# A change to a kernel

A Trainium2 kernel in raw Bass. Each change is traced through the code before it is run; then its result is given, and at the end why.

## The inputs

From the reference program:

~~~python
kernel_name = 'mk_decoder_preln_d1_seqx_r8_bbc4b0'
~~~

The reference program's inputs, by name, type and shape:

~~~text
x: float32 [4, 256, 256]
ctx_2048: float32 [4, 256, 256]
L0_attn_Wq: float32 [256, 2048]
L0_attn_Wk: float32 [256, 2048]
L0_attn_Wv: float32 [256, 2048]
L0_attn_Wo: float32 [2048, 256]
L0_attn_bo: float32 [256]
L0_ffn_gate_weight: float32 [64, 256]
L0_ffn_Wg: float32 [64, 176, 256]
L0_ffn_Wu: float32 [64, 176, 256]
L0_ffn_Wd: float32 [64, 256, 176]
L0_ffn_Sg: float32 [352, 256]
L0_ffn_Su: float32 [352, 256]
L0_ffn_Sd: float32 [256, 352]
~~~

## The kernel

This version passes the check below. Parts that the changes do not touch are left out, as marked.

~~~python
from contextlib import ExitStack
import concourse.bass as bass
from concourse import mybir
ALU = mybir.AluOpType
ACT = mybir.ActivationFunctionType
AX = mybir.AxisListType
F32 = mybir.dt.float32
F32R = mybir.dt.float32r
BF16 = mybir.dt.bfloat16
I32 = mybir.dt.int32
U32 = mybir.dt.uint32
P = 128
QUAD = 32
ALL = slice(None)
BANK = 512
EPS = 1e-5
FLOOR = 1e-6
B, S, D = 4, 256, 256
T = B * S
TILES = T // P
KT = D // P
INNER = 2048
HEAD = 64
GROUP = 512
GROUPS = INNER // GROUP
PAIRS = GROUP // P
TB = S // P
XH = 8
XD = D // XH
XSCALE = 1.0 / float(XD) ** 0.5
E = 64
NG = 8
TOPG = 3
TOPK = 6
CAP = 96
M = 176
MH = M // 2
MHP = 96
MS = 352
MSP = MS // MH
RING = 8
PRING = 4
PAD_E = E + RING
Y_ROWS = T * TOPK
VALS = 6
PAD_V = PAD_E + CAP // VALS
class Chain:
    def __init__(self, eng, sem):
        self.eng, self.sem, self.n, self.off = eng, sem, 0, None
    def link(self, ins):
        ins.then_inc(self.sem, 1)
        self.n += 1
        self.eng.wait_ge(self.sem, self.n if self.off is None else self.off + self.n)
    def enter(self, i, first, per):
        self.off, self.per = (i - first) * per, per
    def leave(self, turns):
        self.off = None
        self.n += (turns - 1) * self.per
def at_least(eng, sem, value):
    if not isinstance(value, int) or value > 0:
        eng.wait_ge(sem, value)
def one(t, i):
    if isinstance(i, int):
        return t[:, i, :]
    return t[:, bass.ds(i, 1), :].rearrange("p a n -> p (a n)")
def col(t, i):
    return t[:, i:i + 1] if isinstance(i, int) else t[:, bass.ds(i, 1)]
def decoder_layer(nc, x_in, ctx_in, wq_in, wk_in, wv_in, wo_in, bo_in, gate_in, wgu_in, wd_in, sgu_in, sd_in, out):
    ctx = ExitStack()
    with ctx:
        def sb(name, shape, dt=F32):
            return ctx.enter_context(nc.sbuf_tensor(name, shape, dt))
        def sem(name):
            return ctx.enter_context(nc.semaphore(name))
        h_rows = nc.dram_tensor("h_rows", (T, D), F32, kind="Internal").ap()
        y_rows = nc.dram_tensor("y_rows", (Y_ROWS + E, D), F32, kind="Internal").ap()
        ps = ctx.enter_context(nc.psum_tensor("ps", [P, 8, BANK], F32))
# ... lines 78 to 82 left out
        iota_c = sb("iota_c", [P, CAP], BF16)
        zeros = sb("zeros", [P, TOPK * D // 2])
        slot_is_own = sb("slot_is_own", [CAP, 1])
        slot_is_last = sb("slot_is_last", [CAP, 1])
        dst_base = sb("dst_base", [CAP, PAD_E])
        eps_t = sb("eps_t", [P, 1])
        bo_row = sb("bo_row", [1, D])
        x_s = sb("x_s", [P, TILES, D])
        xn_s = sb("xn_s", [P, TILES, D])
        stats = sb("stats", [P, TILES, 6])
        mv = sb("mv", [P, TILES, 2])
        std = sb("std", [P, TILES])
        rstd = sb("rstd", [P, TILES])
        ctx_s = sb("ctx_s", [P, B, KT * D])
        gate_s = sb("gate_s", [P, KT, E])
        sgu_s = sb("sgu_s", [P, KT, 2 * MS])
        sd_s = sb("sd_s", [MHP, MSP, D])
        wgu_s = sb("wgu_s", [P, RING, KT * 2 * M])
        wd_s = sb("wd_s", [MHP, RING, 2 * D])
        slot_of = sb("slot_of", [P, TILES, PAD_E])
        vals = sb("vals", [P, TILES, PAD_V, VALS], BF16)
        sh_h = sb("sh_h", [P, 2, MSP, MHP])
        he = sb("he", [CAP, 2, 2, MHP])
        attention_memory = ExitStack()
        ctx.enter_context(attention_memory)
        def sa(name, shape, dt=F32):
            return attention_memory.enter_context(nc.sbuf_tensor(name, shape, dt))
        PART = KT * GROUP
        w_raw = sa("w_raw", [P, 4, PART])
        w_hi = sa("w_hi", [P, 4, PART], F32R)
        w_lo = sa("w_lo", [P, 4, PART], F32R)
        xT_hi = sa("xT_hi", [P, KT, T], F32R)
# ... lines 115 to 141 left out
        g8 = sb("g8", [P, TILES, 8])
        gi8 = sb("gi8", [P, TILES, 8], U32)
        gif = sb("gif", [P, TILES, 8])
        gm = sb("gm", [P, TILES, NG])
        gt = sb("gt", [P, TILES, NG])
        v8 = sb("v8", [P, TILES, 8])
        i8 = sb("i8", [P, TILES, 8], U32)
        i8f = sb("i8f", [P, TILES, 8])
        hT_j = sb("hT_j", [P, 2, KT, P])
        sh_s = sb("sh_s", [P, 2, MS])
        sh_T = sb("sh_T", [MHP, 2, MSP, P])
        ohs = sb("ohs", [P, RING, TILES, CAP], BF16)
        row_of = sb("row_of", [CAP, 1])
        dst_f = sb("dst_f", [CAP, PAD_E])
        src_now = sb("src_now", [CAP, RING], I32)
        dst_now = sb("dst_now", [CAP, RING], I32)
        w_sum = sb("w_sum", [CAP, 1])
        tab = sb("tab", [CAP, VALS])
        w_slot = sb("w_slot", [CAP, PAD_E])
        xe = sb("xe", [CAP, RING, D])
        oe = sb("oe", [CAP, RING, D])
        xeT = sb("xeT", [P, 2, KT, CAP])
        he_a = sb("he_a", [CAP, 2, M])
        heT = sb("heT", [MHP, 2, 2, CAP])
        y_t = [sb(f"y_t{i}", [P, TOPK * D]) for i in range(2)]
        ysum = sb("ysum", [P, 2, D])
        over_s = sb("over_s", [E, D])
        names = """x_loaded bo_loaded ctx_loaded gate_loaded sgu_loaded sd_loaded
            consts zeros_ready y_zeroed dve_step pool_step act_step
            var_ready std_ready xn_ready xT_made xT_moved bo_spread bo_added
# ... lines 172 to 175 left out
            hT_staged sh_gu_made sh_silu sh_mult shT_made shT_moved sh_made sh_added
            vals_ready oh_ready tab_made tab_moved xeT_made xeT_moved gu_made silu_done he_ready heT_made heT_moved
            oe_made oe_moved over_made out_ready out_stored over_loaded""".split()
        s = {n: sem(n) for n in names}
        wgu_loaded = [sem(f"wgu_loaded{i}") for i in range(RING)]
        wd_loaded = [sem(f"wd_loaded{i}") for i in range(RING)]
        gathered = [sem(f"gathered{i}") for i in range(RING)]
        scattered = [sem(f"scattered{i}") for i in range(RING)]
        y_loaded = [sem(f"y_loaded{i}") for i in range(2)]
        w_loaded = [sem(f"w_loaded{n}") for n in "qkvo"]
        block = ctx.enter_context(nc.Block())
        TURNS = E // RING
        PJ = [0, 1]
        KV = 2
        HO = 4
        AT = 6
        AO = 7
        SB = [0, 1, 2, 3]
        TB_ = 4
        AV = [5, 6]
        VT = 7
        PROJ = [("q", h, p) for h in range(2) for p in range(PAIRS)]
        PROJ += [(what, b, t) for b in range(B) for what in "kv" for t in range(TB)]
        NPROJ = len(PROJ)
        NQ = 2 * PAIRS
        WQ, WK, WV, WO = range(4)
        def w_split(g, part):
            return g * 4 + part + 1
        def part_free(eng, g, part):
            if part == WQ:
                at_least(eng, s["projected"], (g - 1) * NPROJ + NQ)
            elif part in (WK, WV):
                at_least(eng, s["projected"], g * NPROJ)
            else:
                at_least(eng, s["attn_made"], g * B * TB)
        @block.sync
        def _(sp):
# ... lines 213 to 215 left out
            def load_group(g):
                cols = slice(g * GROUP, (g + 1) * GROUP) if isinstance(g, int) else bass.ds(g * GROUP, GROUP)
                for part, src in enumerate((wq_in, wk_in, wv_in)):
                    at_least(sp, s["w_lo_ready"], w_split(g - 1, part))
                    sp.dma_start(w_raw[:, part, :].rearrange("p (k n) -> p k n", k=KT),
                                 src[:, cols].rearrange("(k p) n -> p k n", p=P)).then_inc(w_loaded[part], 16)
                at_least(sp, s["w_lo_ready"], w_split(g - 1, WO))
                sp.dma_start(w_raw[:, WO, :].rearrange("p (k n) -> p k n", k=PAIRS),
                             wo_in[cols, :].rearrange("(k p) n -> p k n", p=P)).then_inc(w_loaded[WO], 16)
# ... lines 225 to 232 left out
            for j in range(TILES):
                for i in range(2):
                    rows = P * TOPK // 2
                    sp.dma_start(y_rows[(2 * j + i) * rows:(2 * j + i + 1) * rows, :].rearrange("(p k) n -> p (k n)", p=P),
                                 zeros[:, :]).then_inc(s["y_zeroed"], 16)
            def load_expert(e, turn, i, before):
                if before:
                    sp.wait_ge(s["gu_made"], e - RING + 1)
                sp.dma_start(wgu_s[:, i, :], wgu_in[e] if isinstance(e, int) else
                             wgu_in[bass.ds(e, 1)].rearrange("a p n -> (a p) n")).then_inc(wgu_loaded[i], 16)
                if before:
                    sp.wait_ge(s["oe_made"], e - RING + 1)
                sp.dma_start(wd_s[0:MH, i, :], wd_in[e] if isinstance(e, int) else
                             wd_in[bass.ds(e, 1)].rearrange("a p n -> (a p) n")).then_inc(wd_loaded[i], 16)
            for i in range(RING):
                load_expert(i, 0, i, False)
# ... lines 249 to 259 left out
            for j in range(TILES):
                if j >= 2:
                    sp.wait_ge(s["out_ready"], j - 1)
                sp.dma_start(y_t[j % 2][:, :], y_rows[j * P * TOPK:(j + 1) * P * TOPK, :].rearrange(
                    "(p k) n -> p (k n)", k=TOPK)).then_inc(y_loaded[j % 2], 16)
                if j >= 1:
                    sp.wait_ge(s["out_ready"], j)
# ... lines 267 to 271 left out
        def _(pool):
# ... lines 273 to 281 left out
            def split(g, part):
                pool.wait_ge(s["w_hi_ready"], w_split(g, part))
                pool.tensor_tensor(w_lo[:, part, :], w_raw[:, part, :], w_hi[:, part, :].bitcast(F32),
                                   ALU.subtract).then_inc(s["w_lo_ready"], 1)
# ... lines 286 to 298 left out
            pool.iota(iota_c[:, :], pattern=[[1, CAP]], base=0, channel_multiplier=0,
                      allow_small_or_imprecise_dtypes=True).then_inc(s["consts"], 1)
            link(pool.memset(slot_is_own[:, :], 1.0))
            pool.affine_select(out=slot_is_own[:, :], in_=slot_is_own[:, :], compare_op=ALU.not_equal, fill=0.0,
                               base=-(CAP - 1), pattern=[[0, 1]], channel_multiplier=1).then_inc(s["consts"], 1)
            link(pool.memset(slot_is_last[:, :], 1.0))
            pool.affine_select(out=slot_is_last[:, :], in_=slot_is_last[:, :], compare_op=ALU.is_equal, fill=0.0,
                               base=-(CAP - 1), pattern=[[0, 1]], channel_multiplier=1).then_inc(s["consts"], 1)
            link(pool.iota(dst_base[:, :], pattern=[[1, PAD_E]], base=Y_ROWS, channel_multiplier=0,
                           allow_small_or_imprecise_dtypes=True))
            pool.affine_select(out=dst_base[:, :], in_=dst_base[:, :], compare_op=ALU.is_equal, fill=-1.0,
                               base=-(CAP - 1), pattern=[[0, PAD_E]], channel_multiplier=1).then_inc(s["consts"], 1)
            link(pool.memset(vals[:, :, :, :], 0.0))
            pool.iota(vals[:, :, 0:E, 0], pattern=[[0, TILES], [0, E]], base=0, channel_multiplier=1,
                      allow_small_or_imprecise_dtypes=True).then_inc(s["consts"], 1)
            pool.iota(vals[:, :, 0:E, 1], pattern=[[P, TILES], [0, E]], base=0, channel_multiplier=0,
                      allow_small_or_imprecise_dtypes=True).then_inc(s["consts"], 1)
            pool.memset(slot_of[:, :, :], -1.0).then_inc(s["consts"], 1)
            with pool.Fori(1, GROUPS) as g:
                for part in range(4):
                    split(g, part)
            def cross(b):
                at_least(pool, s["s_made"], b * XH)
                at_least(pool, s["vT_made"], b)
                pool.wait_ge(s["ctx_loaded"], 16)
                pool.wait_ge(s["attn_added"], GROUPS * B)
                pool.tensor_copy(ctx_b[:, :, :].rearrange("p k n -> p (k n)"), one(ctx_s, b)).then_inc(s["ctx_staged"], 1)
                for h in range(XH):
                    pool.wait_ge(s["rcp_done"], b * XH + h + 1)
                    i = h % PRING
                    inverse = prs[:, i, :].rearrange("p (m a) -> p m a", a=1).broadcast_to([P, 2, D])
                    pool.tensor_tensor(p_s[:, i, :, :], p_s[:, i, :, :], inverse, ALU.mult).then_inc(s["p_normed"], 1)
            cross(0)
            with pool.Fori(1, B) as b:
                cross(b)
            def stage_tokens(j0):
                for i in range(2):
                    at_least(pool, s["sh_gu_made"], j0 + i - 1)
                    pool.wait_ge(s["xT_moved"], TILES)
                    src = (xnT[:, :, (j0 + i) * P:(j0 + i + 1) * P] if isinstance(j0, int)
                           else xnT[:, :, bass.ds((j0 + i) * P, P)])
                    pool.tensor_copy(hT_j[:, i, :, :], src).then_inc(s["hT_staged"], 1)
            stage_tokens(0)
            with pool.Fori(1, TILES // 2) as half:
                stage_tokens(half * 2)
            bound = pool.alloc_register()
            def gather(e, turn, i):
                pool.wait_ge(s["tab_moved"], e + 1)
                at_least(pool, s["xeT_made"], e - RING + 1)
                pool.wait_ge(s["h_stored"], 16 * TILES)
                pool.reg_add(bound, pool.zero_reg, T - 1)
                pool.indirect_dma_start(xe[:, i, :], None, h_rows, bass.IndirectOffsetOnAxis(ap=src_now[:, i:i + 1], axis=0),
                                        bounds_check=bound, oob_is_err=False).then_inc(gathered[i], 16)
            def scatter(e, i):
                pool.wait_ge(s["oe_moved"], e + 1)
                pool.wait_ge(s["y_zeroed"], 32 * TILES)
                pool.reg_add(bound, pool.zero_reg, Y_ROWS + E - 1)
                pool.indirect_dma_start(y_rows, bass.IndirectOffsetOnAxis(ap=dst_now[:, i:i + 1], axis=0), oe[:, i, :], None,
                                        bounds_check=bound, oob_is_err=False).then_inc(scattered[i], 16)
            for e in range(RING):
                gather(e, 0, e)
            def turn(r, last=False):
                for i in range(RING):
                    scatter(r * RING + i, i)
                    if not last:
                        gather(r * RING + i + RING, r + 1, i)
            turn(0)
            with pool.Fori(1, TURNS - 1) as r:
                turn(r)
            turn(TURNS - 1, True)
        @block.scalar
        def _(act):
            def root(n):
                act.wait_ge(s["var_ready"], n)
                nc.scalar.activation(std[:, :], mv[:, :, 1], ACT.Sqrt, bias=eps_t[:, 0:1]).then_inc(s["std_ready"], 1)
            def move_transposed(first, to):
                for c in range(TILES // 2):
                    act.wait_ge(s["xT_made"], first + c + 1)
                    nc.scalar.copy(to[:, :, 2 * c * P:(2 * c + 2) * P].rearrange("p k (i n) -> p k i n", i=2),
                                   ps[:, c, :].rearrange("p (i k n) -> p k i n", i=2, k=KT)).then_inc(s["xT_moved"], 1)
            def split(g, part):
                act.wait_ge(w_loaded[part], g * 16 + 16)
                part_free(act, g, part)
                nc.scalar.copy(w_hi[:, part, :], w_raw[:, part, :]).then_inc(s["w_hi_ready"], 1)
# ... lines 383 to 386 left out
            def high_heads(N, t):
                act.wait_ge(s["aT_made"], N * TB + t + 1)
                at_least(act, s["attn_made"], (N - 1) * TB + t + 1)
                nc.scalar.copy(aT_hi[:, :, t * P:(t + 1) * P],
                               ps[:, AT, :].rearrange("p (a n) -> p a n", a=PAIRS)).then_inc(s["aT_hi_ready"], 1)
            def move_projection(g, n):
# ... lines 393 to 405 left out
                ins.then_inc(s["proj_moved"], 1)
            def attend(g, first=False, last=False):
                for n in range(NPROJ):
                    move_projection(g, n)
                    if n in (2, 3) and not first:
                        high_heads(g * B - 1, n - 2)
                    if n == NQ - 1:
                        for part in (WK, WV, WO):
                            split(g, part)
                    if n >= NQ + 2 * TB and (n - NQ) % (2 * TB) >= TB:
                        high_heads(g * B + (n - NQ) // (2 * TB) - 1, (n - NQ) % TB)
                    if n == NQ + 4 * TB - 1 and not last:
                        split(g + 1, WQ)
# ... lines 419 to 425 left out
            def cross(b):
                act.wait_ge(s["vT_made"], b + 1)
                at_least(act, s["av_made"], b * XH)
                nc.scalar.copy(vT_s[:, :, :], ps[:, VT, :].rearrange("p (k n) -> p k n", k=KT)).then_inc(s["vT_moved"], 1)
                for h in range(XH):
                    act.wait_ge(s["max_ready"], b * XH + h + 1)
                    at_least(act, s["t_made"], b * XH + h - PRING + 1)
                    for m in range(2):
                        ins = nc.scalar.activation(p_s[:, h % PRING, m, :], ps[:, SB[h % 4], m * D:(m + 1) * D], ACT.Exp,
                                                   bias=nmx[:, h % PRING, m:m + 1], scale=XSCALE,
                                                   accum_out=psm[:, h % PRING, m:m + 1])
                    ins.then_inc(s["exp_done"], 1)
# ... lines 438 to 444 left out
            def shared(j0):
                for i in range(2):
                    act.wait_ge(s["sh_gu_made"], j0 + i + 1)
                    at_least(act, s["sh_mult"], j0 + i - 1)
                    nc.scalar.activation(sh_s[:, i, :], ps[:, 0, 0:MS], ACT.Silu).then_inc(s["sh_silu"], 1)
                    act.wait_ge(s["shT_made"], j0 + i + 1)
                    at_least(act, s["sh_made"], j0 + i - 1)
                    nc.scalar.copy(sh_T[:, i, :, :], ps[0:MHP, 2, :].rearrange("p (k n) -> p k n", k=MSP)).then_inc(s["shT_moved"], 1)
# ... lines 453 to 457 left out
            def silu(e, i):
                act.wait_ge(s["gu_made"], e + 1)
                at_least(act, s["he_ready"], e - 1)
                nc.scalar.activation(he_a[:, i % 2, :], ps[0:CAP, i % 2, 0:M], ACT.Silu).then_inc(s["silu_done"], 1)
            def move_heT(e, i):
                act.wait_ge(s["heT_made"], e + 1)
                at_least(act, s["oe_made"], e - 1)
                nc.scalar.copy(heT[:, i % 2, :, :], ps[0:MHP, 3, 0:2 * CAP].rearrange("p (k n) -> p k n", k=2)).then_inc(s["heT_moved"], 1)
            def move_oe(e, turn, i):
                act.wait_ge(s["oe_made"], e + 1)
                if not isinstance(turn, int) or turn > 0:
                    act.wait_ge(scattered[i], turn * 16)
                nc.scalar.copy(dst_now[:, i:i + 1], col(dst_f, e))
                nc.scalar.mul(oe[:, i, :], ps[0:CAP, 4 + i % 2, 0:D], col(w_slot, e)).then_inc(s["oe_moved"], 1)
            silu(0, 0)
            silu(1, 1)
            move_heT(0, 0)
            def turn(r, last=False):
                for i in range(RING):
                    e = r * RING + i
                    if not last or i < RING - 2:
                        silu(e + 2, i)
                    if not last or i < RING - 1:
                        move_heT(e + 1, i + 1)
                    move_oe(e, r, i)
# ... lines 483 to 487 left out
        def _(dve):
            chain = Chain(dve, s["dve_step"])
            link = chain.link
            def flat(t):
                return t[:, :, :].rearrange("p a n -> p (a n)")
# ... lines 493 to 518 left out
            nc.vector.tensor_tensor(x_s[:, :, :], x_s[:, :, :],
                                    ps[:, 7, 0:D].rearrange("p (a n) -> p a n", a=1).broadcast_to([P, TILES, D]),
                                    ALU.add).then_inc(s["bo_added"], 1)
            dve.wait_ge(s["bo_added"], 1)
            def lay_kv(N):
                dve.wait_ge(s["kv_made"], N + 1)
                at_least(dve, s["heads_made"], N * TB)
                kv = ps[:, KV:KV + 2, :].rearrange("p a (c n) -> p (a c) n", c=2)
                for h in range(2):
                    r = slice(h * HEAD, (h + 1) * HEAD)
                    ins = nc.vector.tensor_copy(kv_s[r, :, h, :], kv[r, :, h * (HEAD + 1):(h + 1) * (HEAD + 1)])
                ins.then_inc(s["kv_laid"], 1)
# ... lines 531 to 544 left out
            def low_heads(N, t):
                dve.wait_ge(s["aT_hi_ready"], N * TB + t + 1)
                cols = slice(t * P, (t + 1) * P)
                nc.vector.tensor_tensor(aT_lo[:, :, cols], ps[:, AT, :].rearrange("p (a n) -> p a n", a=PAIRS),
                                        aT_hi[:, :, cols].bitcast(F32), ALU.subtract).then_inc(s["aT_lo_ready"], 1)
            def add_attention(N, b):
                dve.wait_ge(s["attn_made"], (N + 1) * TB)
                xs = x_s[:, 2 * b:2 * b + 2, :].rearrange("p a n -> p (a n)")
                at_least(dve, s["attn_added"], N)
                nc.vector.tensor_tensor(xs, xs, ps[:, AO, :], ALU.add).then_inc(s["attn_added"], 1)
            def finish(N, b, lay_next):
                for t in range(TB):
                    norm_heads(N, t)
                for t in range(TB):
                    low_heads(N, t)
                if lay_next:
                    lay_kv(N + 1)
                add_attention(N, b)
            def attend(g, first=False):
                if not first:
                    finish(g * B - 1, B - 1, False)
                lay_kv(g * B)
                for b in range(B - 1):
                    finish(g * B + b, b, True)
# ... lines 569 to 574 left out
            def add_cross(b, half):
                dve.wait_ge(s["av_made"], b * XH + 4 * half + 4)
                dve.wait_ge(s["q_ready"], b + 1)
                xs = one(x_s, b * 2 + half)
                nc.vector.tensor_tensor(xs, xs, ps[:, AV[half], 0:D], ALU.add).then_inc(s["av_added"], 1)
            def cross(b):
                at_least(dve, s["s_made"], b * XH)
# ... lines 582 to 586 left out
                for h in range(XH + 3):
                    if h < XH:
# ... lines 589 to 593 left out
                        nc.vector.tensor_scalar(nmx[:, h % PRING, :], mx[:, h % PRING, :], -XSCALE, None,
                                                ALU.mult).then_inc(s["max_ready"], 1)
                    if 1 <= h <= XH:
                        i = (h - 1) % PRING
# ... lines 598 to 619 left out
            def spread(t):
                return t.rearrange("p (j a) -> p j a", a=1).broadcast_to(wide)
# ... lines 622 to 637 left out
            for n in range(TOPG):
                chosen = gif[:, :, n:n + 1].broadcast_to([P, TILES, NG])
                link(nc.vector.tensor_tensor((gt if n else gm)[:, :, :], groups, chosen, ALU.is_equal))
                if n:
                    link(nc.vector.tensor_tensor(gm[:, :, :], gm[:, :, :], gt[:, :, :], ALU.add))
            link(nc.vector.tensor_tensor(flat(tmp).rearrange("p (c n) -> p c n", n=E // NG),
                                         flat(sc).rearrange("p (c n) -> p c n", n=E // NG),
                                         flat(gm).rearrange("p (c a) -> p c a", a=1).broadcast_to([P, TILES * NG, E // NG]),
                                         ALU.mult))
            for j in range(TILES):
                ins = nc.vector.max(v8[:, j, :], tmp[:, j, :])
# ... lines 649 to 653 left out
            experts = iota_e[:, :].rearrange("p (a n) -> p a n", a=1).broadcast_to(wide)
            for n in range(TOPK):
                chosen = i8f[:, :, n:n + 1].broadcast_to(wide)
                if n == 0:
                    link(nc.vector.tensor_tensor(rank1[:, :, :], experts, chosen, ALU.is_equal))
                    continue
                link(nc.vector.tensor_tensor(oh[:, :, :], experts, chosen, ALU.is_equal))
                link(nc.vector.scalar_tensor_tensor(out=rank1[:, :, :], in0=oh[:, :, :], scalar=float(n + 1),
                                                    in1=rank1[:, :, :], op0=ALU.mult, op1=ALU.add))
            nc.vector.tensor_scalar(mask_b[:, :, :], rank1[:, :, :], 0.0, None, ALU.is_gt).then_inc(s["mask_ready"], 1)
            link(nc.vector.tensor_scalar(mask[:, :, :], rank1[:, :, :], 0.0, None, ALU.is_gt))
            link(nc.vector.tensor_tensor(w_te[:, :, :], tmp[:, :, :], mask[:, :, :], ALU.mult))
            nc.vector.tensor_copy(vals[:, :, 0:E, 2], rank1[:, :, :])
            link(nc.vector.tensor_copy(vals[:, :, 0:E, 3], w_te[:, :, :]))
# ... lines 668 to 671 left out
            dve.wait_ge(s["pos_made"], 1)
            link(nc.vector.tensor_scalar(cnt1[:, :], ps[:, 6, 0:E], -1.0, None, ALU.add))
            link(nc.vector.tensor_copy(flat(pos), ps[:, 5, :]))
            last_one = cnt1[:, :].rearrange("p (a n) -> p a n", a=1).broadcast_to(wide)
            link(nc.vector.tensor_tensor(ra[:, :, :], pos[:, :, :], last_one, ALU.is_equal))
            link(nc.vector.scalar_tensor_tensor(out=rb[:, :, :], in0=pos[:, :, :], scalar=float(CAP - 1), in1=ra[:, :, :],
                                                op0=ALU.is_lt, op1=ALU.max))
            link(nc.vector.tensor_tensor(rb[:, :, :], rb[:, :, :], mask[:, :, :], ALU.mult))
            link(nc.vector.tensor_scalar(ra[:, :, :], pos[:, :, :], float(CAP - 1), 1.0, ALU.min, ALU.add))
            link(nc.vector.tensor_tensor(ra[:, :, :], ra[:, :, :], rb[:, :, :], ALU.mult))
            link(nc.vector.tensor_scalar(slot_of[:, :, 0:E], ra[:, :, :], -1.0, None, ALU.add))
            nc.vector.scalar_tensor_tensor(out=w_over[:, :, :], in0=pos[:, :, :], scalar=float(CAP - 1),
                                           in1=w_te[:, :, :], op0=ALU.is_ge, op1=ALU.mult).then_inc(s["over_ready"], 1)
            def one_hot(e, i):
                at_least(dve, s["tab_made"], e - RING + 1)
                slots = (slot_of[:, :, e:e + 1] if isinstance(e, int) else slot_of[:, :, bass.ds(e, 1)])
                nc.vector.tensor_tensor(ohs[:, i % RING, :, :], slots.broadcast_to([P, TILES, CAP]),
                                        iota_c[:, :].rearrange("p (a n) -> p a n", a=1).broadcast_to([P, TILES, CAP]),
                                        ALU.is_equal).then_inc(s["oh_ready"], 1)
            def tables(e, i):
                dve.wait_ge(s["tab_made"], e + 1)
                at_least(dve, s["xeT_made"], e - RING + 1)
                link(nc.vector.tensor_copy(tab[:, :], ps[0:CAP, 6, 0:VALS]))
                link(nc.vector.tensor_tensor(src_now[:, i:i + 1], tab[:, 0:1], tab[:, 1:2], ALU.add))
                link(nc.vector.tensor_reduce(w_sum[:, :], tab[:, 3:6], AX.X, ALU.add))
                nc.vector.tensor_scalar(col(w_slot, e), w_sum[:, :], slot_is_own[:, 0:1], slot_is_last[:, 0:1],
                                        ALU.mult, ALU.add)
                link(nc.vector.scalar_tensor_tensor(out=row_of[:, :], in0=src_now[:, i:i + 1], scalar=float(TOPK),
                                                    in1=tab[:, 2:3], op0=ALU.mult, op1=ALU.add))
                nc.vector.tensor_scalar(col(dst_f, e), row_of[:, :], slot_is_own[:, 0:1], col(dst_base, e),
                                        ALU.mult, ALU.add).then_inc(s["tab_moved"], 1)
            def move_xeT(e, i):
                dve.wait_ge(s["xeT_made"], e + 1)
                at_least(dve, s["gu_made"], e - 1)
                nc.vector.tensor_copy(xeT[:, i % 2, :, :].rearrange("p k n -> p (k n)"),
                                      ps[:, 2, 0:KT * CAP]).then_inc(s["xeT_moved"], 1)
            def mult(e, i):
                dve.wait_ge(s["silu_done"], e + 1)
                at_least(dve, s["heT_made"], e - 1)
                nc.vector.tensor_tensor(he[:, i % 2, :, 0:MH], he_a[:, i % 2, :].rearrange("p (k n) -> p k n", k=2),
                                        ps[0:CAP, i % 2, M:2 * M].rearrange("p (k n) -> p k n", k=2),
                                        ALU.mult).then_inc(s["he_ready"], 1)
            def shared(j0):
                for i in range(2):
                    dve.wait_ge(s["sh_silu"], j0 + i + 1)
                    at_least(dve, s["shT_made"], j0 + i - 1)
                    nc.vector.tensor_tensor(sh_h[:, i, :, 0:MH], sh_s[:, i, :].rearrange("p (k n) -> p k n", k=MSP),
                                            ps[:, 1, 0:MS].rearrange("p (k n) -> p k n", k=MSP), ALU.mult).then_inc(s["sh_mult"], 1)
                    dve.wait_ge(s["sh_made"], j0 + i + 1)
                    xs = one(x_s, j0 + i)
                    nc.vector.tensor_tensor(xs, xs, ps[:, 3, 0:D], ALU.add).then_inc(s["sh_added"], 1)
            shared(0)
            with dve.Fori(1, TILES // 2) as half:
                shared(half * 2)
            dve.wait_ge(s["dve_step"], chain.n)
            def next_tables(first, end):
                for e in range(first, end):
                    one_hot(e + 1, e + 1)
                    tables(e, e)
            one_hot(0, 0)
            next_tables(0, RING // 2)
            move_xeT(0, 0)
            move_xeT(1, 1)
            mult(0, 0)
            next_tables(RING // 2, RING // 2 + 2)
            move_xeT(2, 0)
            mult(1, 1)
            next_tables(RING // 2 + 2, RING)
            def turn(r, last=False):
                for i in range(RING):
                    e = r * RING + i
                    if not last or i < RING - 2:
                        mult(e + 2, i)
                    if not last or i < RING - 3:
                        move_xeT(e + 3, i + 3)
                    if not last:
                        tables(e + RING, i)
                        one_hot(e + RING + 1, i + 1)
            before = chain.n
            turn(0)
            with dve.Fori(1, TURNS - 1) as r:
                chain.enter(r, 1, chain.n - before)
                turn(r)
            chain.leave(TURNS - 2)
            turn(TURNS - 1, True)
            dve.wait_ge(s["sh_added"], TILES)
            for j in range(TILES):
                dve.wait_ge(y_loaded[j % 2], 16 * (j // 2 + 1))
                link(nc.vector.tensor_reduce(ysum[:, j % 2, :], y_t[j % 2][:, :].rearrange("p (k n) -> p n k", k=TOPK), AX.X, ALU.add))
                link(nc.vector.tensor_tensor(x_s[:, j, :], x_s[:, j, :], ysum[:, j % 2, :], ALU.add))
                dve.wait_ge(s["over_made"], j + 1)
                nc.vector.tensor_tensor(x_s[:, j, :], x_s[:, j, :], ps[:, j % 4, 0:D], ALU.add).then_inc(s["out_ready"], 1)
        @block.tensor
        def _(pe):
            def transpose_all(first, ready):
                pe.wait_ge(s["xn_ready"], ready)
                for c in range(TILES // 2):
                    for i in range(2):
                        for k in range(KT):
                            q = i * KT + k
                            ins = pe.transpose(ps[:, c, q * P:(q + 1) * P], xn_s[:, 2 * c + i, k * P:(k + 1) * P], ident[:, :])
                    ins.then_inc(s["xT_made"], 1)
# ... lines 774 to 779 left out
            def exact(bank, pairs):
                n = 0
                for (l_hi, l_lo), (r_hi, r_lo) in pairs:
                    for lhsT, rhs in ((l_hi, r_hi), (l_hi, r_lo), (l_lo, r_hi)):
                        ins = pe.matmul(bank, lhsT, rhs, start=(n == 0), stop=(n == 3 * len(pairs) - 1))
                        n += 1
                return ins
            def parts(hi, lo, *at):
                return hi[at], lo[at]
            def project(g, n):
                what, b, t = PROJ[n]
# ... lines 791 to 796 left out
                for k in range(KT):
                    if what == "q":
                        lhsT = parts(w_hi, w_lo, ALL, WQ, slice(k * GROUP + t * P, k * GROUP + (t + 1) * P))
                        rhs = parts(xT_hi, xT_lo, ALL, k, slice(b * GROUP, (b + 1) * GROUP))
                    else:
                        lhsT = parts(xT_hi, xT_lo, ALL, k, slice((TB * b + t) * P, (TB * b + t + 1) * P))
                        rhs = parts(w_hi, w_lo, ALL, WK if what == "k" else WV, slice(k * GROUP, (k + 1) * GROUP))
                    pairs.append((lhsT, rhs))
                exact(ps[:, PJ[n % 2], :], pairs).then_inc(s["projected"], 1)
            def keys_values(g, b):
                pe.wait_ge(s["proj_moved"], g * NPROJ + NQ + (b + 1) * 2 * TB)
                at_least(pe, s["kv_laid"], g * B + b)
                for p in range(PAIRS):
                    for t in range(TB):
                        ins = pe.matmul(ps[:, KV + p // 2, (p % 2) * D:(p % 2) * D + 2 * (HEAD + 1)],
                                        k_s[:, t, p * P:(p + 1) * P], v_s[:, t, 2 * p:2 * p + 2, :].rearrange("p a n -> p (a n)"),
                                        start=(t == 0), stop=(t == TB - 1))
                ins.then_inc(s["kv_made"], 1)
            def heads(N, b, t):
                if t == 0:
                    pe.wait_ge(s["kv_laid"], N + 1)
                at_least(pe, s["heads_normed"], N * TB + t)
                for p in range(PAIRS):
                    w = 2 * (HEAD + 1)
                    ins = pe.matmul(ps[:, HO + p // 2, (p % 2) * w:(p % 2 + 1) * w], qT[:, p, (b * TB + t) * P:(b * TB + t + 1) * P],
                                    kv_s[:, p, :, :].rearrange("p a n -> p (a n)"), start=True, stop=True)
                ins.then_inc(s["heads_made"], 1)
            def transpose_heads(N, t):
                pe.wait_ge(s["heads_normed"], N * TB + t + 1)
                at_least(pe, s["aT_lo_ready"], N * TB + t)
                for p in range(PAIRS):
                    ins = pe.transpose(ps[:, AT, p * P:(p + 1) * P], a_s[:, t, 2 * p:2 * p + 2, :].rearrange("p a n -> p (a n)"),
                                       ident[:, :])
                ins.then_inc(s["aT_made"], 1)
            def attention_out(g, N, b, t):
                pe.wait_ge(s["aT_lo_ready"], N * TB + t + 1)
                if t == 0:
                    at_least(pe, s["attn_added"], N)
                    if b == 0:
                        pe.wait_ge(s["w_lo_ready"], w_split(g, WO))
                exact(ps[:, AO, t * D:(t + 1) * D],
                      [(parts(aT_hi, aT_lo, ALL, p, slice(t * P, (t + 1) * P)),
                        parts(w_hi, w_lo, ALL, WO, slice(p * D, (p + 1) * D))) for p in range(PAIRS)]).then_inc(s["attn_made"], 1)
            def attend(g, first=False):
                N, b = g * B - 1, B - 1
# ... lines 842 to 853 left out
                for b in range(B - 1):
                    N = g * B + b
# ... lines 856 to 928 left out
            for j in range(TILES):
                for i in range(j + 1):
                    pe.matmul(ps[:, 5, j * E:(j + 1) * E], (before_b if i == j else ones_b)[:, :], mask_b[:, i, :],
                              start=(i == 0), stop=(i == j))
            for i in range(TILES):
# ... lines 934 to 941 left out
            def shared(j0):
                for i in range(2):
                    pe.wait_ge(s["hT_staged"], j0 + i + 1)
                    at_least(pe, s["sh_mult"], j0 + i)
                    for half in range(2):
                        for k in range(KT):
                            ins = pe.matmul(ps[:, half, 0:MS], hT_j[:, i, k, :], sgu_s[:, k, half * MS:(half + 1) * MS],
                                            start=(k == 0), stop=(k == KT - 1))
                    ins.then_inc(s["sh_gu_made"], 1)
                    pe.wait_ge(s["sh_mult"], j0 + i + 1)
                    at_least(pe, s["shT_moved"], j0 + i)
                    for k in range(MSP):
                        ins = pe.transpose(ps[0:MHP, 2, k * P:(k + 1) * P], sh_h[:, i, k, :], ident[:, :])
                    ins.then_inc(s["shT_made"], 1)
                    pe.wait_ge(s["shT_moved"], j0 + i + 1)
                    at_least(pe, s["sh_added"], j0 + i)
                    for k in range(MSP):
                        ins = pe.matmul(ps[:, 3, 0:D], sh_T[:, i, k, :], sd_s[:, k, :], start=(k == 0), stop=(k == MSP - 1))
                    ins.then_inc(s["sh_made"], 1)
            shared(0)
            with pe.Fori(1, TILES // 2) as half:
                shared(half * 2)
            pe.wait_ge(s["sh_added"], TILES)
            pe.wait_ge(s["overT_moved"], 1)
            pe.wait_ge(s["vals_ready"], 1)
            WIDE = CAP // VALS
            def table(e, i):
                pe.wait_ge(s["oh_ready"], e + 1)
                at_least(pe, s["tab_moved"], e)
                for j in range(TILES):
                    v = vals[:, j, e:e + WIDE, :] if isinstance(e, int) else vals[:, j, bass.ds(e, WIDE), :]
                    ins = pe.matmul(ps[0:CAP, 6, 0:WIDE * VALS], ohs[:, i % RING, j, :], v.rearrange("p a n -> p (a n)"), start=(j == 0), stop=(j == TILES - 1))
                ins.then_inc(s["tab_made"], 1)
            def transpose_tokens(e, turn, i):
                pe.wait_ge(gathered[i % RING], turn * 16 + 16)
                at_least(pe, s["xeT_moved"], e)
                for k in range(KT):
                    ins = pe.transpose(ps[:, 2, k * CAP:(k + 1) * CAP], xe[:, i % RING, k * P:(k + 1) * P], ident[0:CAP, 0:CAP])
                ins.then_inc(s["xeT_made"], 1)
            def gate_up(e, turn, i):
                pe.wait_ge(wgu_loaded[i % RING], turn * 16 + 16)
                pe.wait_ge(s["xeT_moved"], e + 1)
                at_least(pe, s["he_ready"], e - 1)
                for k in range(KT):
                    ins = pe.matmul(ps[0:CAP, i % 2, 0:2 * M], xeT[:, i % 2, k, :], wgu_s[:, i % RING, k * 2 * M:(k + 1) * 2 * M],
                                    start=(k == 0), stop=(k == KT - 1))
                ins.then_inc(s["gu_made"], 1)
            def transpose_hidden(e, i):
                pe.wait_ge(s["he_ready"], e + 1)
                at_least(pe, s["heT_moved"], e)
                for k in range(2):
                    ins = pe.transpose(ps[0:MHP, 3, k * CAP:(k + 1) * CAP], he[:, i % 2, k, :], ident[0:CAP, 0:CAP])
                ins.then_inc(s["heT_made"], 1)
            def down(e, turn, i):
                pe.wait_ge(wd_loaded[i % RING], turn * 16 + 16)
                pe.wait_ge(s["heT_moved"], e + 1)
                at_least(pe, s["oe_moved"], e - 1)
                for k in range(2):
                    ins = pe.matmul(ps[0:CAP, 4 + i % 2, 0:D], heT[:, i % 2, k, :], wd_s[:, i % RING, k * D:(k + 1) * D],
                                    start=(k == 0), stop=(k == 1))
                ins.then_inc(s["oe_made"], 1)
            for e in range(RING // 2):
                table(e, e)
            transpose_tokens(0, 0, 0)
            transpose_tokens(1, 0, 1)
            gate_up(0, 0, 0)
            for e in range(RING // 2, RING // 2 + 2):
                table(e, e)
            transpose_tokens(2, 0, 2)
            gate_up(1, 0, 1)
            transpose_hidden(0, 0)
            for e in range(RING // 2 + 2, RING):
                table(e, e)
            def turn(r, last=False):
                for i in range(RING):
                    e = r * RING + i
                    if not last or i < RING - 2:
                        gate_up(e + 2, r + (i + 2) // RING, i + 2)
                    if not last or i < RING - 1:
                        transpose_hidden(e + 1, i + 1)
                    down(e, r, i)
                    if not last or i < RING - 3:
                        transpose_tokens(e + 3, r + (i + 3) // RING, i + 3)
                    if not last:
                        table(e + RING, i)
            turn(0)
            with pe.Fori(1, TURNS - 1) as r:
                turn(r)
            turn(TURNS - 1, True)
            pe.wait_ge(s["over_loaded"], 16)
            pe.wait_ge(s["oe_moved"], E)
            for j in range(TILES):
                at_least(pe, s["out_ready"], j - 3)
                pe.matmul(ps[:, j % 4, 0:D], w_overT[:, j * P:(j + 1) * P], over_s[:, :], start=True, stop=True).then_inc(s["over_made"], 1)
def kernel(x, ctx_2048, L0_attn_Wq, L0_attn_Wk, L0_attn_Wv, L0_attn_Wo, L0_attn_bo, L0_ffn_gate_weight,
           L0_ffn_Wg, L0_ffn_Wu, L0_ffn_Wd, L0_ffn_Sg, L0_ffn_Su, L0_ffn_Sd):
    import numpy as np
    import concourse.bacc as bacc
    from concourse.bass_utils import run_bass_kernel_spmd
    def by_rows(w):
        return np.ascontiguousarray(np.asarray(w).T.reshape(KT, P, -1).transpose(1, 0, 2))
    gu = np.concatenate([np.asarray(L0_ffn_Wg), np.asarray(L0_ffn_Wu)], axis=1)
    arrays = {
# ... lines 1045 to 1059 left out
    args = [nc.dram_tensor(k, v.shape, mybir.dt.from_np(v.dtype), kind="ExternalInput").ap() for k, v in arrays.items()]
    args.append(nc.dram_tensor("out", (T, D), F32, kind="ExternalOutput").ap())
    decoder_layer(nc, *args)
    r = run_bass_kernel_spmd(nc, [arrays], core_ids=[0])
    return r.results[0]["out"].reshape(B, S, D)
~~~

## The check

Each version is built for the chip and then run in the instruction-level simulator with its race detector on. The run must end, and the outputs must be finite and agree with the reference within bounds. A version can fail by a data race, a semaphore race, a deadlock, NaN or inf, wrong values, a read of memory that it has not written, or a refusal by the build. The simulator fills memory that was never written with NaN and refuses most reads of bytes that still belong to an earlier tile.

## Change 1, to the kernel above

~~~diff
--- before.py
+++ after.py
@@ -99,7 +99,7 @@
         sd_s = sb("sd_s", [MHP, MSP, D])
         wgu_s = sb("wgu_s", [P, RING, KT * 2 * M])
         wd_s = sb("wd_s", [MHP, RING, 2 * D])
-        slot_of = sb("slot_of", [P, TILES, PAD_E])
+        slot_of = sb("slot_of", [P, TILES, PAD_E], BF16)
         vals = sb("vals", [P, TILES, PAD_V, VALS], BF16)
         sh_h = sb("sh_h", [P, 2, MSP, MHP])
         he = sb("he", [CAP, 2, 2, MHP])
@@ -151,12 +151,12 @@
         sh_s = sb("sh_s", [P, 2, MS])
         sh_T = sb("sh_T", [MHP, 2, MSP, P])
         ohs = sb("ohs", [P, RING, TILES, CAP], BF16)
-        row_of = sb("row_of", [CAP, 1])
+        row_of = sb("row_of", [CAP, 2])
         dst_f = sb("dst_f", [CAP, PAD_E])
         src_now = sb("src_now", [CAP, RING], I32)
         dst_now = sb("dst_now", [CAP, RING], I32)
-        w_sum = sb("w_sum", [CAP, 1])
-        tab = sb("tab", [CAP, VALS])
+        w_sum = sb("w_sum", [CAP, 2])
+        tab = sb("tab", [CAP, 2, VALS])
         w_slot = sb("w_slot", [CAP, PAD_E])
         xe = sb("xe", [CAP, RING, D])
         oe = sb("oe", [CAP, RING, D])
@@ -185,6 +185,8 @@
         w_loaded = [sem(f"w_loaded{n}") for n in "qkvo"]
         block = ctx.enter_context(nc.Block())
         TURNS = E // RING
+        WIDE = CAP // VALS
+        TAB = 4
         PJ = [0, 1]
         KV = 2
         HO = 4
@@ -343,7 +345,7 @@
                 stage_tokens(half * 2)
             bound = pool.alloc_register()
             def gather(e, turn, i):
-                pool.wait_ge(s["tab_moved"], e + 1)
+                pool.wait_ge(s["tab_moved"], turn * (RING // 2) + i // 2 + 1)
                 at_least(pool, s["xeT_made"], e - RING + 1)
                 pool.wait_ge(s["h_stored"], 16 * TILES)
                 pool.reg_add(bound, pool.zero_reg, T - 1)
@@ -689,17 +691,20 @@
                                         iota_c[:, :].rearrange("p (a n) -> p a n", a=1).broadcast_to([P, TILES, CAP]),
                                         ALU.is_equal).then_inc(s["oh_ready"], 1)
             def tables(e, i):
-                dve.wait_ge(s["tab_made"], e + 1)
-                at_least(dve, s["xeT_made"], e - RING + 1)
-                link(nc.vector.tensor_copy(tab[:, :], ps[0:CAP, 6, 0:VALS]))
-                link(nc.vector.tensor_tensor(src_now[:, i:i + 1], tab[:, 0:1], tab[:, 1:2], ALU.add))
-                link(nc.vector.tensor_reduce(w_sum[:, :], tab[:, 3:6], AX.X, ALU.add))
-                nc.vector.tensor_scalar(col(w_slot, e), w_sum[:, :], slot_is_own[:, 0:1], slot_is_last[:, 0:1],
+                dve.wait_ge(s["tab_made"], e + 2)
+                at_least(dve, s["xeT_made"], e - RING + 2)
+                two = slice(e, e + 2) if isinstance(e, int) else bass.ds(e, 2)
+                q = i % TAB * WIDE * VALS
+                link(nc.vector.tensor_copy(tab[:, :, :], ps[0:CAP, 6, q:q + 2 * WIDE * VALS].rearrange(
+                    "p (a n) -> p a n", a=2)[:, :, 0:VALS]))
+                link(nc.vector.tensor_tensor(src_now[:, i:i + 2], tab[:, :, 0], tab[:, :, 1], ALU.add))
+                link(nc.vector.tensor_reduce(w_sum[:, :], tab[:, :, 3:6], AX.X, ALU.add))
+                nc.vector.tensor_scalar(w_slot[:, two], w_sum[:, :], slot_is_own[:, 0:1], slot_is_last[:, 0:1],
                                         ALU.mult, ALU.add)
-                link(nc.vector.scalar_tensor_tensor(out=row_of[:, :], in0=src_now[:, i:i + 1], scalar=float(TOPK),
-                                                    in1=tab[:, 2:3], op0=ALU.mult, op1=ALU.add))
-                nc.vector.tensor_scalar(col(dst_f, e), row_of[:, :], slot_is_own[:, 0:1], col(dst_base, e),
-                                        ALU.mult, ALU.add).then_inc(s["tab_moved"], 1)
+                link(nc.vector.scalar_tensor_tensor(out=row_of[:, :], in0=src_now[:, i:i + 2], scalar=float(TOPK),
+                                                    in1=tab[:, :, 2], op0=ALU.mult, op1=ALU.add))
+                nc.vector.scalar_tensor_tensor(out=dst_f[:, two], in0=row_of[:, :], scalar=slot_is_own[:, 0:1],
+                                               in1=dst_base[:, two], op0=ALU.mult, op1=ALU.add).then_inc(s["tab_moved"], 1)
             def move_xeT(e, i):
                 dve.wait_ge(s["xeT_made"], e + 1)
                 at_least(dve, s["gu_made"], e - 1)
@@ -725,8 +730,9 @@
                 shared(half * 2)
             dve.wait_ge(s["dve_step"], chain.n)
             def next_tables(first, end):
-                for e in range(first, end):
+                for e in range(first, end, 2):
                     one_hot(e + 1, e + 1)
+                    one_hot(e + 2, e + 2)
                     tables(e, e)
             one_hot(0, 0)
             next_tables(0, RING // 2)
@@ -745,7 +751,8 @@
                     if not last or i < RING - 3:
                         move_xeT(e + 3, i + 3)
                     if not last:
-                        tables(e + RING, i)
+                        if i % 2 == 1:
+                            tables(e + RING - 1, i - 1)
                         one_hot(e + RING + 1, i + 1)
             before = chain.n
             turn(0)
@@ -964,66 +971,82 @@
             pe.wait_ge(s["sh_added"], TILES)
             pe.wait_ge(s["overT_moved"], 1)
             pe.wait_ge(s["vals_ready"], 1)
-            WIDE = CAP // VALS
-            def table(e, i):
-                pe.wait_ge(s["oh_ready"], e + 1)
-                at_least(pe, s["tab_moved"], e)
-                for j in range(TILES):
+            def table(e, i, turn, parts=range(TILES)):
+                for j in parts:
+                    if j == 0:
+                        pe.wait_ge(s["oh_ready"], e + 1)
+                        at_least(pe, s["tab_moved"], turn * (RING // 2) + i // 2 - TAB // 2 + 1)
                     v = vals[:, j, e:e + WIDE, :] if isinstance(e, int) else vals[:, j, bass.ds(e, WIDE), :]
-                    ins = pe.matmul(ps[0:CAP, 6, 0:WIDE * VALS], ohs[:, i % RING, j, :], v.rearrange("p a n -> p (a n)"), start=(j == 0), stop=(j == TILES - 1))
-                ins.then_inc(s["tab_made"], 1)
-            def transpose_tokens(e, turn, i):
+                    q = i % TAB * WIDE * VALS
+                    ins = pe.matmul(ps[0:CAP, 6, q:q + WIDE * VALS], ohs[:, i % RING, j, :], v.rearrange("p a n -> p (a n)"),
+                                    start=(j == 0), stop=(j == TILES - 1))
+                    if j == TILES - 1:
+                        ins.then_inc(s["tab_made"], 1)
+            def no_table(k):
+                pass
+            def transpose_tokens(e, turn, i, beside=no_table):
                 pe.wait_ge(gathered[i % RING], turn * 16 + 16)
                 at_least(pe, s["xeT_moved"], e)
                 for k in range(KT):
                     ins = pe.transpose(ps[:, 2, k * CAP:(k + 1) * CAP], xe[:, i % RING, k * P:(k + 1) * P], ident[0:CAP, 0:CAP])
-                ins.then_inc(s["xeT_made"], 1)
-            def gate_up(e, turn, i):
+                    if k == KT - 1:
+                        ins.then_inc(s["xeT_made"], 1)
+                    beside(k)
+            def gate_up(e, turn, i, beside=no_table):
                 pe.wait_ge(wgu_loaded[i % RING], turn * 16 + 16)
                 pe.wait_ge(s["xeT_moved"], e + 1)
                 at_least(pe, s["he_ready"], e - 1)
                 for k in range(KT):
                     ins = pe.matmul(ps[0:CAP, i % 2, 0:2 * M], xeT[:, i % 2, k, :], wgu_s[:, i % RING, k * 2 * M:(k + 1) * 2 * M],
                                     start=(k == 0), stop=(k == KT - 1))
-                ins.then_inc(s["gu_made"], 1)
-            def transpose_hidden(e, i):
+                    if k == KT - 1:
+                        ins.then_inc(s["gu_made"], 1)
+                    beside(k)
+            def transpose_hidden(e, i, beside=no_table):
                 pe.wait_ge(s["he_ready"], e + 1)
                 at_least(pe, s["heT_moved"], e)
                 for k in range(2):
                     ins = pe.transpose(ps[0:MHP, 3, k * CAP:(k + 1) * CAP], he[:, i % 2, k, :], ident[0:CAP, 0:CAP])
-                ins.then_inc(s["heT_made"], 1)
-            def down(e, turn, i):
+                    if k == 1:
+                        ins.then_inc(s["heT_made"], 1)
+                    beside(k)
+            def down(e, turn, i, beside=no_table):
                 pe.wait_ge(wd_loaded[i % RING], turn * 16 + 16)
                 pe.wait_ge(s["heT_moved"], e + 1)
                 at_least(pe, s["oe_moved"], e - 1)
                 for k in range(2):
                     ins = pe.matmul(ps[0:CAP, 4 + i % 2, 0:D], heT[:, i % 2, k, :], wd_s[:, i % RING, k * D:(k + 1) * D],
                                     start=(k == 0), stop=(k == 1))
-                ins.then_inc(s["oe_made"], 1)
+                    if k == 1:
+                        ins.then_inc(s["oe_made"], 1)
+                    beside(k)
             for e in range(RING // 2):
-                table(e, e)
+                table(e, e, 0)
             transpose_tokens(0, 0, 0)
             transpose_tokens(1, 0, 1)
             gate_up(0, 0, 0)
             for e in range(RING // 2, RING // 2 + 2):
-                table(e, e)
+                table(e, e, 0)
             transpose_tokens(2, 0, 2)
             gate_up(1, 0, 1)
             transpose_hidden(0, 0)
             for e in range(RING // 2 + 2, RING):
-                table(e, e)
+                table(e, e, 0)
+            TABLE_PARTS = [[(0, 1), (2, 3)], [(4, 5), (6, 7)]]
+            def beside(step, r, i, last):
+                if last:
+                    return no_table
+                return lambda k: table((r + 1) * RING + i, i, r + 1, TABLE_PARTS[step][k])
             def turn(r, last=False):
                 for i in range(RING):
                     e = r * RING + i
                     if not last or i < RING - 2:
-                        gate_up(e + 2, r + (i + 2) // RING, i + 2)
+                        gate_up(e + 2, r + (i + 2) // RING, i + 2, beside(0, r, i, last))
                     if not last or i < RING - 1:
                         transpose_hidden(e + 1, i + 1)
-                    down(e, r, i)
+                    down(e, r, i, beside(1, r, i, last))
                     if not last or i < RING - 3:
                         transpose_tokens(e + 3, r + (i + 3) // RING, i + 3)
-                    if not last:
-                        table(e + RING, i)
             turn(0)
             with pe.Fori(1, TURNS - 1) as r:
                 turn(r)
~~~

### Trace

1. Hunks in order.
- `slot_of` becomes BF16.
- `row_of` and `w_sum` become [CAP,2]; `tab` becomes [CAP,2,VALS].
- `WIDE` (16) moves up; `TAB = 4` is new.
- `gather` waits `tab_moved >= turn*4 + i//2 + 1`.
- DVE `tables` handles experts e and e+1, reads bank 6 at q = i%4*96, and increments `tab_moved` once per pair.
- `next_tables` steps by 2 with two `one_hot` calls.
- DVE `turn` calls `tables` only at odd i.
- PE `table` writes bank 6 columns q:q+96, waits `tab_moved >= turn*4 + i//2 - 1`, and is split into parts.
- The four PE helpers get a `beside` hook; the table parts go inside `gate_up` and `down`.

2. Is BF16 enough for `slot_of`? Values run from -1 to CAP-1 = 95, all exact in BF16. Pool's memset of -1.0 still covers all PAD_E columns, and `one_hot` compares against BF16 `iota_c`. The values are unchanged.

3. Counting `tab_moved`. The prologue runs tables(0), (2), (4), (6), giving 4. Each of turns 0 to 6 gives 4 more, 32 in all. gather(e) needs pair e//2, count e//2+1. For e=0: 1. For e=13 (turn 1, i 5): 4+2+1 = 7 = 13//2+1. For e=63 (turn 7, i 7): 28+3+1 = 32. These match. The chain makes 4 calls × 4 links = 16 per turn, and `chain.n - before` takes that number from the code.

4. Reuse of `src_now`. tables(e) overwrites columns i and i+1, last read by gathers e-8 and e-7. `at_least(dve, s["xeT_made"], e - RING + 2)` covers the transpose of e-7, which waited on `gathered`. For e=8 the value 2 covers transposes 0 and 1, so the reuse is ordered.

5. Shapes. The largest PSUM span is q=192, 192:384, inside 512 columns. The rearrange gives [96,2,96] cut to [96,2,6], matching `tab`. `tab[:, :, 0]`, `src_now[:, i:i+2]`, `dst_base[:, two]` and the reduce output are all [96,2], starting at partition 0. `dst_f` and `w_slot` get columns 0 to 63, the range `move_oe` reads. `move_oe(e)` follows `oe_made` e+1, then gather(e), then `tab_moved` of its pair, which orders the read.

6. Accumulation in bank 6. Table groups are issued one after another: j=0..3 beside `gate_up`, j=4..7 beside `down`. The matmuls in between go to banks i%2, 3 and 4+i%2. The Trainium skill, PSUM page, says a first matmul clears the bits of only its own bank and keeps the data. A new table's start therefore leaves finished neighbours readable, and no open group in bank 6 is cut. In every non-last turn each i has both a `gate_up` and a `down`, so each table 8 to 63 gets its 8 matmuls.

7. Column reuse in bank 6. table(e) overwrites the columns of e-4, whose pair is e//2-2, read when `tab_moved` reaches e//2-1. The wait is turn*4 + i//2 - 1, which equals e//2-1. For e=4: 1. For e=8: 3. For e=63: 30. Reuse of the same bytes is ordered.

8. Is the bank itself free while DVE reads it? In the passing code `at_least(pe, s["tab_moved"], e)` held table(e) until DVE had finished reading table e-1. DVE read only after `tab_made` e+1. Bank 6 thus alternated strictly between the engines. That wait is now replaced. The prologue runs as follows.
- DVE: one_hot(0), (1), (2), so `oh_ready` reaches 3; then tables(0) waits `tab_made >= 2`.
- PE: table(0) and table(1) have wait value -1, which `at_least` skips; `tab_made` reaches 2.
- PE: table(2,2,0) waits `oh_ready >= 3`, already met or about to be. Its `tab_moved` value is 0*4 + 1 - 2 + 1 = 0, also skipped. It issues eight matmuls into `ps[0:96, 6, 192:288]`.
- DVE: released by the same `tab_made` = 2, runs `tensor_copy(tab, ps[0:CAP, 6, 0:192]...)`.

The DVE read is ordered only after table 1. Table 2 depends only on one_hot(2), which comes before that read. No semaphore links the two. Both touch bank 6, partitions 0 to 95, which are quadrants 0 to 2. The Trainium skill, PSUM page, says two engines on one bank and quadrant at once collide even on disjoint columns, that colliding reads return wrong data, and that PSUM must be guarded by bank rather than by address. This is an unordered PE write and DVE read of one bank.

9. The steady state has the same shape. In turn 0 at i=1, DVE runs tables(8, 0) after `tab_made >= 10`, which comes from PE's `down` at i=1. At i=2, PE's table(10) needs `oh_ready >= 11`. DVE issues one_hot(10) after tables(8) at i=1, behind the `link` wait on the copy, so that write is ordered after the read. Table 11 needs one_hot(11) at i=2, also later. tables(10) at i=3 precedes one_hot(12), which table 12 needs. Corrected: for the copies made inside the turns the `oh_ready` wait closes the conflict.

10. The rest of the prologue. DVE order: tables(0), oh3, oh4, tables(2), ..., oh5, oh6, tables(4), ..., oh7, oh8, tables(6). oh4 precedes tables(2), and table(4) waits only `tab_moved >= 1`. It can run during the copy in tables(2), although two transposes and a `gate_up` come first on PE. Similarly, table(6) waits `>= 2` against tables(4), and table(8) waits `>= 3` against tables(6). These are three more unordered pairs, all later than step 8.

11. Deadlock check.
- Prologue: tables(2) needs table 3, which needs oh3, issued earlier. tables(4) needs tables 4 and 5, which follow gate_up(0), which needs move_xeT(0), issued earlier on DVE.
- Turn 0, i=0: table(8) needs `tab_moved` 3 and oh8, both from the prologue.
- i=1: table(9) needs oh9 from DVE i=0, after move_xeT(3), whose transpose PE issues at the end of i=0. DVE's tables(8) comes after move_xeT(4), which needs PE's end of i=1, and that needs gather(4) from the prologue.
- gather(8) needs `tab_moved` 5 from DVE i=1, and blocks Pool ahead of scatter(1). The first waiter on scatter(1) is move_oe(9) in turn 1. PE's i=1 does not depend on it.
- one_hot(e) waits `tab_made >= e-7`, long met.

No cycle appears in these trips, and the later turns repeat the same offsets.

12. Space: growth is a few dozen bytes, and `slot_of` shrinks by 1152 bytes per partition. The partly left-out functions are not touched by the diff.

13. Weighing. Counts, shapes, accumulation flags and byte reuse all close, and no deadlock was found. The first fault met is step 8: table(2) writes bank 6 with no wait against the copy in tables(0). The missing order exists on every schedule. The pairs of step 10 follow it. The forecast is a PSUM bank conflict reported as a data race. The remaining doubt is whether the detector flags disjoint columns of one bank.

Verdict before the run: it fails with a data race (chance of passing: 17 in 100).

### Result

The version failed with a data race.

~~~text
PsumBankConflict: PSUM bank conflict (core 0): PE WRITE(ps) and the earlier DVE READ(ps) both use PSUM bank 6, partitions 0-31, and nothing orders them: the earlier instruction is DVE instruction #487 and engine PE is only synchronized with DVE instructions through #486.
Prior Instruction I-2392 : DVE TensorCopy wait:S[tab_made]>=2 out=[dt.float32@tab_set:[[12, 96], [1, 12]]] in=[dt.float32@ps_set+3072:[[4096, 96], [96, 2], [1, 6]]]  update:S[dve_step]++1
Current Instruction I-4281 :  PE Matmult wait:S[oh_ready]>=3 out=[dt.float32@ps_set+3264:[[4096, 96], [1, 96]]] in=[dt.bfloat16@vals_set+12:[[4224, 128], [1, 96]], dt.bfloat16@ohs_set+1536:[[6144, 128], [1, 96]]] start_tensor_calc=True stop_tensor_calc=False tile_size=(128, 128) tile_position=(0, 0) 
~~~

## Trying a fix

Step 8 found this fault: the message's DVE TensorCopy, waiting `tab_made` >= 2, is the copy in tables(0), and the PE Matmult, waiting `oh_ready` >= 3, is table(2), at ps byte offset 3264, bank 6 column 192. A repair must separate adjacent pairs by bank; this also closes the three pairs of step 10.

~~~diff
--- before.py
+++ after.py
@@ -695,6 +695,5 @@
                 at_least(dve, s["xeT_made"], e - RING + 2)
                 two = slice(e, e + 2) if isinstance(e, int) else bass.ds(e, 2)
-                q = i % TAB * WIDE * VALS
-                link(nc.vector.tensor_copy(tab[:, :, :], ps[0:CAP, 6, q:q + 2 * WIDE * VALS].rearrange(
+                link(nc.vector.tensor_copy(tab[:, :, :], ps[0:CAP, 6 + i % TAB // 2, 0:2 * WIDE * VALS].rearrange(
                     "p (a n) -> p a n", a=2)[:, :, 0:VALS]))
                 link(nc.vector.tensor_tensor(src_now[:, i:i + 2], tab[:, :, 0], tab[:, :, 1], ALU.add))
@@ -978,6 +977,6 @@
                         at_least(pe, s["tab_moved"], turn * (RING // 2) + i // 2 - TAB // 2 + 1)
                     v = vals[:, j, e:e + WIDE, :] if isinstance(e, int) else vals[:, j, bass.ds(e, WIDE), :]
-                    q = i % TAB * WIDE * VALS
-                    ins = pe.matmul(ps[0:CAP, 6, q:q + WIDE * VALS], ohs[:, i % RING, j, :], v.rearrange("p a n -> p (a n)"),
+                    q = i % 2 * WIDE * VALS
+                    ins = pe.matmul(ps[0:CAP, 6 + i % TAB // 2, q:q + WIDE * VALS], ohs[:, i % RING, j, :], v.rearrange("p a n -> p (a n)"),
                                     start=(j == 0), stop=(j == TILES - 1))
                     if j == TILES - 1:
~~~

Pairs alternate between banks 6 and 7. The existing `tab_moved` wait for pair p requires pair p-2 to have been copied, and that is now the previous user of its whole bank. Counts and waits stay unchanged. No printed expert-phase line uses bank 7. The risk is an earlier reader of bank 7 in a left-out line, though PE waits for `sh_added` and `overT_moved` first; a hidden second fault is also possible. Passing is likely. Chance of passing: 86 in 100.

The patched version passed the check.

The run confirms that the check no longer finds a conflict; the patched version was not run on a chip. The patch cures the fault: adjacent pairs use different banks, and no wait is added. It gives up only bank 7. Three claims need correcting. "byte offset 3264" is an offset in fp32 elements, 6·512 + 192. "must separate adjacent pairs by bank" is too strong, since a stricter wait would also order them. "the three pairs of step 10" are two.

## Why change 1 failed

The deciding rule is in the Trainium skill, PSUM page: two engines on one bank and quadrant at once collide even on disjoint columns. Before the change, `at_least(pe, s["tab_moved"], e)` made PE and DVE take turns on the bank. On a chip, harm comes whenever the two accesses overlap in time: that page reports a collision error and mostly wrong data for the colliding read.

The trace in hindsight. Step 8 decided it and holds. Step 10 is false in its first pair: table(4) cannot run during the copy in tables(2), because `transpose_tokens(1, 0, 1)` and `gate_up(0, 0, 0)` come before it on PE and wait for `xeT_moved >= 1`, which `move_xeT(0, 0)` gives only after tables(2) on DVE. That leaves two later unordered pairs, not three. The doubt in step 13 is settled: the detector flags disjoint columns of one bank. The two remaining pairs were not reached in the failing run; in the patched version each lands on different banks (table 6 in bank 7 against tables(4) in bank 6, table 8 in bank 6 against tables(6) in bank 7).

To carry over. When a change packs several slots into one PSUM bank and loosens the producer's wait to cover only reuse of the same columns, check that waits order every PE write against every VectorE or ScalarE access to that bank and quadrant, starting with the prologue trips where the wait value falls to 0 or below and is skipped.
